# A change to a kernel

A Trainium2 kernel in Tile. Each change is traced through the code before it is run; then its result is given, and at the end why.

## The inputs

From the reference program:

~~~python
kernel_name = 'mk_gnn_ffn_d1_gnn_r16_c94e8f'
~~~

The reference program's inputs, by name, type and shape:

~~~text
x: float32 [3125, 768]
src: int32 [50000]
dst: int32 [50000]
L0_gnn_W1: float32 [768, 768]
L0_gnn_a_src1: float32 [8, 96]
L0_gnn_a_dst1: float32 [8, 96]
L0_gnn_b1: float32 [768]
L0_gnn_W2: float32 [768, 768]
L0_gnn_a_src2: float32 [1, 768]
L0_gnn_a_dst2: float32 [1, 768]
L0_gnn_b2: float32 [768]
L0_ffn_router_w: float32 [8, 768]
L0_ffn_probe_w: float32 [24, 768]
L0_ffn_router_emb: float32 [8, 24]
L0_ffn_fatigue: float32 [8]
L0_ffn_energy: float32 [8]
L0_ffn_w_fast1: float32 [8, 768, 192]
L0_ffn_w_slow1: float32 [8, 768, 192]
L0_ffn_h_fast1: float32 [8, 768, 192]
L0_ffn_m_gate1: float32 [8]
L0_ffn_b1: float32 [8, 192]
L0_ffn_w_fast2: float32 [8, 192, 768]
L0_ffn_w_slow2: float32 [8, 192, 768]
L0_ffn_h_fast2: float32 [8, 192, 768]
L0_ffn_m_gate2: float32 [8]
L0_ffn_b2: float32 [8, 768]
~~~

## The kernel

This version passes the check below. Parts that the changes do not touch are left out, as marked.

~~~python
import math
from contextlib import ExitStack
import numpy as np
import concourse.bass as bass
import concourse.tile as tile
from concourse import mybir
F32 = mybir.dt.float32
F16 = mybir.dt.float16
BF = mybir.dt.bfloat16
I32 = mybir.dt.int32
AF = mybir.ActivationFunctionType
OP = mybir.AluOpType
AX = mybir.AxisListType
PSUM = bass.MemoryType.PSUM
DRAM = bass.MemoryType.DRAM
N = 3125
C = 768
E = 50000
NT = 25
NP = NT * 128
NB = 49
ET = 9
EC = 391
EP = 51456
LO = [0, 0, 8, 16, 24, 32, 40, 40, 40]
WIN = 24
RW = 16 + 2 * C
GW = RW + 32
H1 = 8
# ... lines 30 to 37 stand in the diff
def constants():
    p = np.arange(128)
    c16 = np.zeros((128, 128 + 64 + ET * WIN + 128 + 128 + MT), np.float16)
    c16[:, :128] = np.eye(128)
    c16[:, 128:192] = np.arange(64)
    o = 192 + ET * WIN
    c16[:, 192:o] = (np.array(LO)[:, None] + np.arange(WIN)).reshape(-1)
    c16[:, o:o + 128] = p[:, None] < p[None, :]
    c16[:, o + 128:o + 256] = p
    c16[:, o + 256:] = np.arange(MT)
    c32 = np.zeros((128, 128 + 126 + 126 + 8 + 2 + MT + NT), np.float32)
    c32[:, :128] = np.eye(128)
    j = np.arange(126)
    c32[:, 128:254] = 64 * (j // ET)
    c32[:, 254:380] = np.array(LO)[j % ET]
    c32[:, 380:388] = np.arange(8)
    c32[:, 388] = 128 - p
    c32[:, 389] = p < N - 128 * (NT - 1)
    c32[:, 390:390 + MT] = np.arange(MT)
    c32[:, 390 + MT:] = 31 - np.arange(NT)
    return {"c16": c16, "c32": c32}
class K:
    pass
def build(tc, a, upto=99):
    nc = tc.nc
    V, A, T, G, SY = nc.vector, nc.scalar, nc.tensor, nc.gpsimd, nc.sync
    es = ExitStack()
    with es:
        per = es.enter_context(tc.tile_pool(name="per", bufs=1))
        dram = es.enter_context(tc.tile_pool(name="dram", bufs=1, space=DRAM))
        pstack = es.enter_context(ExitStack())
        gnn = pstack.enter_context(tc.tile_pool(name="gnn", bufs=1, side="right"))
        def dtile(name, shape, dt):
            if name in a:
                return a[name]
            return dram.tile(shape, dt, name=name)
        tab1 = dtile("tab1", [NP, RW // 2], I32)
        tab2 = dtile("tab2", [NP, RW // 2], I32)
        c16 = per.tile([128, 448 + ET * WIN + MT], F16)
        SY.dma_start(c16, a["c16"])
        c32 = per.tile([128, 390 + MT + NT], F32)
        SY.dma_start(c32, a["c32"])
        idh = c16[:, 0:128]
        iota64 = c16[:, 128:192]
        iwin = c16[:, 192:192 + ET * WIN].rearrange("p (t d) -> p t d", t=ET)
        o = 192 + ET * WIN
        tril = c16[:, o:o + 128]
        iota128 = c16[:, o + 128:o + 256]
        iota56h = c16[:, o + 256:]
        idf = c32[:, 0:128]
        iota8 = c32[:, 380:388]
        iota56 = c32[:, 390:390 + MT]
        NFL = 256
        flg = per.tile([128, 2, NFL], F32)
        V.memset(flg, 0.0)
        nflag = [0, 0]
        def flag(kind=0):
            nflag[kind] += 1
            return flg[:, kind, nflag[kind] - 1:nflag[kind]]
        idx = gnn.tile([128, NB * ET], I32)
        drel = gnn.tile([128, NB * ET], F16)
        alall = gnn.tile([128, NT, 16], F32)
        aldm = gnn.tile([128, NB, 2, 2, 16], F16)
        V.memset(aldm, 0.0)
        ones = per.tile([128, 128], F16)
        V.memset(ones, 1.0)
        w2h = gnn.tile([128, 6, C], F16)
        w2l = gnn.tile([128, 6, C], F16)
        v2 = gnn.tile([96, 8, 4], F16)
        rwh = gnn.tile([128, 6, 2, RR], F16)
        w1d = dram.tile([8, 128, W1W], F16, name="w1d")
        w2d = dram.tile([8, 97, W2W], F16, name="w2d")
        tab3 = dtile("tab3", [NP, C], I32)
        rt = per.tile([128, NT, RR], F32)
        rf = per.tile([128, 6, RR], F32)
        b1c = gnn.tile([96, H1], F32)
        SY.dma_start(b1c, a["b1"].rearrange("(h p) -> p h", h=H1))
        lnb = gnn.tile([128, 1], F32)
        V.memset(lnb, 14 * math.log(2.0))
        def rsqrt(out, var, t, scale, eps=1e-5):
# ... lines 118 to 211 left out
        with ExitStack() as p1:
# ... lines 213 to 263 left out
            def prep_w1(k):
# ... lines 265 to 267 left out
                for j in range(2):
                    tm = sb.tile([128, C], F32, name="tm")
                    (V, G)[j].tensor_tensor(tm, w1r[k], avec[:, j], op=OP.mult)
# ... lines 271 to 281 left out
            cnt = one.tile([128, NB + 1], F32)
            cnth = one.tile([128, NB + 1], F16)
            cjunk = one.tile([128, EC], F16)
            stf = one.tile([128, NB + 1], F32)
            sti = one.tile([128, NB + 1], I32)
# ... lines 287 to 291 left out
            def starts():
                V.tensor_copy(cnth, cnt)
                ps = pp.tile([128, NB + 1], F32, name="misc")
# ... lines 295 to 297 left out
                d = one.tile([128, NB], F32)
                V.tensor_tensor(d, stf[:, 1:], stf[:, :NB], op=OP.subtract)
# ... lines 300 to 353 left out
            def moe1(e):
# ... lines 355 to 357 left out
                G.tensor_tensor(r[0], r[0], r[2], op=OP.add)
# ... lines 359 to 363 left out
                SY.dma_start(w1d[e][:, 0:W1W - 192], o.rearrange("p k l c -> p (k l c)"))
            def moe2(e):
# ... lines 366 to 370 left out
                G.tensor_tensor(r[0][0:96], r[0][0:96], r[2][0:96], op=OP.add)
# ... lines 372 to 376 left out
                SY.dma_start(w2d[e], o.rearrange("p k l c -> p (k l c)"))
            def moe_bias():
# ... lines 379 to 385 left out
                G.memset(br, 0.0)
# ... lines 387 to 389 left out
                SY.dma_start(w1d.rearrange("e p c -> p e c")[:, :, W1W - 192:], br)
# ... lines 391 to 443 left out
            for i in range(NT):
# ... lines 445 to 453 left out
                if i < 7:
                    counts(7 * i, min(7 * i + 7, NB))
                if i == 7:
                    counts(NB, NB + 1)
# ... lines 458 to 462 left out
                if 10 <= i < 20:
                    for b in range(5 * (i - 10), min(NB, 5 * (i - 9))):
# ... lines 465 to 511 left out
        for j in range(3):
            g = big[:, j * ET * GW:(j + 1) * ET * GW].rearrange("p (t c) -> p t c", t=ET)
            G.memset(g[:, :, RW:], 0.0)
            GB.append(g)
        w2s = big[0:97, 0:8 * W2W].rearrange("p (e c) -> p e c", e=8)
        w1s = big[:, 8 * W2W:].rearrange("p (e c) -> p e c", e=8)
# ... lines 518 to 521 left out
        for j in range(2):
            r = mid.tile([128, 3, 2, H1], BF, name=f"rd{j}")
            V.memset(r, 0.0)
            RD.append(r)
        later = [[] for _ in range(5)]
        def layer(lp, pp, tab, H, aldm, smm, epi, bg=None, last=None):
# ... lines 528 to 531 left out
            def gather(b, t):
                G.indirect_dma_start(out=GB[b % 3][:, t, 0:RW].bitcast(I32), out_offset=None, in_=tab,
                                     in_offset=bass.IndirectOffsetOnAxis(ap=idx[:, ET * b + t:ET * b + t + 1], axis=0))
            def oh(b):
                OH[b] = lp.tile([128, ET + 1, 64], F16, name="oh", bufs=4)
                V.tensor_tensor(OH[b][:, :ET], iota64[:, None, :].to_broadcast([128, ET, 64]),
                                drel[:, ET * b:ET * b + ET, None].to_broadcast([128, ET, 64]), op=OP.is_equal)
                V.memset(OH[b][:, ET], 0.0)
            def tr(b):
                pt = pp.tile([128, 5, 128], F16, name="pt")
                for j in range(5):
                    T.transpose(pt[:, j, :], OH[b][:, 2 * j:2 * j + 2, :], idh)
                OT[b] = lp.tile([128, 5, 128], F16, name="oT", bufs=3)
                A.activation(OT[b], pt, AF.Copy)
            def ex(b):
                EE[b] = pp.tile([128, 512], F32, name="erz", bufs=2)
                e = EE[b][:, 0:10 * NCH].rearrange("p (j q n) -> p j (q n)", j=5, q=2)
                for j in range(5):
                    for hl in range(2):
                        T.matmul(e[:, j, :], OT[b][:, j, :], aldm[:, b, hl].rearrange("p q n -> p (q n)"),
                                 start=(hl == 0), stop=(hl == 1))
            def wt1(b):
                e = EE[b][:, 0:10 * NCH].rearrange("p (t n) -> p t n", n=NCH)[:, 0:ET]
                g = GB[b % 3][:, :, 0:2 * H].bitcast(F32)
                wk = AL[b] = K()
                u = lp.tile([128, ET, H], F32, name="u")
                V.tensor_tensor(u, e[:, :, 0:H], g, op=OP.add)
                V.scalar_tensor_tensor(u, u, 0.2, u, op0=OP.mult, op1=OP.max)
                V.tensor_tensor(u, u, e[:, :, H:], op=OP.subtract)
                wk.w = lp.tile([128, ET, H], F32, name="w")
                A.activation(wk.w, u, AF.Exp, bias=lnb, scale=2.0 ** -6)
                wk.mk = lp.tile([128, ET, WIN], mybir.dt.int16, name="mk")
                V.tensor_tensor(wk.mk, iwin, drel[:, ET * b:ET * b + ET, None].to_broadcast([128, ET, WIN]),
                                op=OP.is_equal)
                V.tensor_scalar(wk.w, wk.w, 2.0 ** 15, None, op0=OP.min)
                wk.h = lp.tile([128, 2, ET, H], F16, name="wh")
                A.activation(wk.h[:, 0], wk.w, AF.Copy)
                V.tensor_scalar(wk.mk, wk.mk, -1.0, None, op0=OP.mult)
                V.tensor_tensor(wk.h[:, 1], wk.w, wk.h[:, 0], op=OP.subtract)
            def zz(b):
                z = EE[b][:, 400:400 + H]
                wk = AL[b]
                for t in range(ET):
                    for hl in range(2):
                        T.matmul(z, OH[b][:, t:t + 2, :].rearrange("p t d -> p (t d)"), wk.h[:, hl, t, :],
                                 start=(t == 0 and hl == 0), stop=(t == ET - 1 and hl == 1))
            def wt2(b):
                z = EE[b][0:64, 400:400 + H]
                zc = lp.tile([64, H], F32, name="zc")
                V.tensor_scalar(zc, z, 1e-30, None, op0=OP.max)
                V.reciprocal(zc, zc)
                rd = RD[b % 2]
                rb = rd[0:64, :, 0, 0:H]
                V.tensor_copy(rb[:, 0], zc)
                V.tensor_tensor(zc, zc, rb[:, 0], op=OP.subtract)
                V.tensor_copy(rb[:, 1], zc)
                V.tensor_tensor(rb[:, 2], zc, rb[:, 1], op=OP.subtract)
                A.activation(rd[64:128, :, 1, 0:H], rb, AF.Copy)
            def rr(b):
                r = EE[b][:, 320:320 + 10 * H].rearrange("p (j q n) -> p j q n", j=5, q=2)
                for j in range(5):
                    for s in range(3):
                        T.matmul(r[:, j], OT[b][:, j, :], RD[b % 2][:, s, :, 0:H], start=(s == 0), stop=(s == 2))
            def wt3(b):
                r = EE[b][:, 320:320 + 10 * H].rearrange("p (t n) -> p t n", n=H)[:, 0:ET]
                wk = AL[b]
                wk.al = lp.tile([128, ET, H], F32, name="al")
                V.scalar_tensor_tensor(wk.al, wk.w, 2.0 ** 14, r, op0=OP.mult, op1=OP.mult)
                wk.ap = lp.tile([128, ET, 2, H, 2], F16, name="ap")
                A.activation(wk.ap[:, :, 0], wk.al[:, :, :, None].to_broadcast([128, ET, H, 2]), AF.Copy)
            def wt4(b):
                wk = AL[b]
                V.tensor_tensor(wk.ap[:, :, 1], wk.al[:, :, :, None].to_broadcast([128, ET, H, 2]), wk.ap[:, :, 0],
                                op=OP.subtract)
                S[b] = lp.tile([128, ET, 2, H, WIN], F16, name="S")
                V.tensor_tensor(
                    S[b].bitcast(I32).rearrange("p t l h d -> p t (l h) d"),
                    wk.mk.bitcast(I32)[:, :, None, :].to_broadcast([128, ET, 2 * H, WIN // 2]),
                    wk.ap.bitcast(I32).rearrange("p t l h d -> p t (l h) d").to_broadcast([128, ET, 2 * H, WIN // 2]),
                    op=OP.bitwise_and)
            with tc.manual_schedule():
                for b in range(3):
                    for t in range(ET):
                        gather(b, t)
# ... lines 616 to 621 stand in the diff
                    if on(1):
# ... lines 623 to 628 stand in the diff
                        for t in range(0, 4):
                            smm(it, t, S[it])
                            if on(3):
                                gather(it + 3, t)
                    some(2, 1)
                    if on(1):
                        zz(it + 1)
                    if on(3):
                        oh(it + 3)
                    some(0, 1)
                    some(2, 1)
                    if on(1):
                        wt2(it + 1)
                        rr(it + 1)
                    if on(0):
                        for t in range(4, ET):
                            smm(it, t, S[it])
                            if on(3):
                                gather(it + 3, t)
                    some(1, 1)
                    if on(1):
                        wt3(it + 1)
                        wt4(it + 1)
                    some(1, 4)
                    some(3, 3)
                    if on(2):
                        ex(it + 2)
# ... lines 656 to 663 stand in the diff
                    todo = [list(x) for x in later]
                    for x in later:
                        x.clear()
                    def step(n):
                        for f in todo[n]:
                            f()
                        steps[n]()
                    if on(1):
                        wt1(it + 1)
                    step(0)
                    if on(0):
                        for t in range(0, 4):
                            smm(it, t, S[it])
                            if on(3):
                                gather(it + 3, t)
                    if on(1):
                        zz(it + 1)
                    if on(0):
                        for t in range(4, 7):
                            smm(it, t, S[it])
                            if on(3):
                                gather(it + 3, t)
                    if on(3):
                        oh(it + 3)
                    if on(1):
                        wt2(it + 1)
                        rr(it + 1)
                    step(1)
                    if on(1):
                        wt3(it + 1)
                    if on(0):
                        for t in range(7, ET):
                            smm(it, t, S[it])
                            if on(3):
                                gather(it + 3, t)
                    step(2)
                    if on(1):
                        wt4(it + 1)
                    step(3)
                    if on(2):
                        ex(it + 2)
                    if on(3):
                        tr(it + 3)
                    step(4)
        al2 = mid.tile([128, NT, 2], F32)
        with ExitStack() as l1:
            lp = l1.enter_context(tc.tile_pool(name="l1", bufs=2))
            pp = l1.enter_context(tc.tile_pool(name="l1p", bufs=1, space=PSUM))
            Y, VH, VL = {}, {}, {}
            def smm1(b, t, S):
                if t == 0:
                    Y[b] = pp.tile([128, H1, 2, 64], F32, name="Y", bufs=2)
                y, g, lo = Y[b], GB[b % 3], LO[t]
                for h in range(H1):
                    c = 16 + D1 * h
                    T.matmul(y[:, h, :, lo:lo + WIN], g[:, t, c:c + 128], S[:, t, :, h, :],
                             start=(t == 0 and h % 4 == 0), stop=False, skip_group_check=True)
                    T.matmul(y[:, h, 0, lo:lo + WIN], g[:, t, c + C:c + C + 128], S[:, t, 0, h, :],
                             start=False, stop=(t == ET - 1), skip_group_check=True)
            def epi1(b):
                y = Y.pop(b)
                i, par = divmod(b, 2)
                q = K()
                def s0():
                    q.a = lp.tile([96, H1, 64], F32, name="ea")
                    for h in range(H1):
                        A.activation(q.a[:, h], y[0:96, h, 0], AF.Identity, bias=b1c[:, h:h + 1], scale=2.0 ** -20)
                def s1():
                    V.scalar_tensor_tensor(q.a, y[0:96, :, 1], 2.0 ** -20, q.a, op0=OP.mult, op1=OP.add)
                    q.e = lp.tile([96, H1, 64], F32, name="ee")
                    A.activation(q.e, q.a, AF.Exp)
                def s2():
                    V.tensor_scalar(q.a, q.a, 0.0, -1.0, op0=OP.max, op1=OP.add)
                def s3():
                    V.scalar_tensor_tensor(q.a, q.e, 1.0, q.a, op0=OP.min, op1=OP.add)
                    if par == 0:
                        VH[i] = lp.tile([96, H1, 128], F16, name="vh")
                        VL[i] = lp.tile([96, H1, 128], F16, name="vl")
                        if b == NB - 1:
                            V.memset(VH[i], 0.0)
# ... lines 744 to 748 left out
                def s4():
                    if par == 0 and b < NB - 1:
# ... lines 751 to 772 left out
                    later[1].append(lo)
                    later[3].append(fin)
                return [s0, s1, s2, s3, s4]
            layer(lp, pp, tab1, H1, aldm, smm1, epi1)
        def drive(gen, bg):
            def run():
                try:
                    bg[next(gen)].append(run)
# ... lines 781 to 784 left out
        for ph in range(2):
            m = (MA, MT - MA)[ph]
# ... lines 787 to 791 left out
            LS.append(q)
        def lists(one, bank, ph):
            n, m, L = (PA, NT)[ph], (MA, MT - MA)[ph], LS[ph]
# ... lines 795 to 822 left out
            while d < n + 1:
# ... lines 824 to 844 left out
            if ph == 0:
                V.tensor_scalar(rse, ts, -1.0, float(MA), op0=OP.mult, op1=OP.add)
# ... lines 847 to 898 left out
                                slt[:, n0:n0 + w, None].to_broadcast([128, w, m]), op=OP.is_equal)
                V.tensor_tensor(om[:, 0:w], oe[:, 0:w, None, :].to_broadcast([128, w, 4, m]),
                                vx[:, n0:n0 + w, :, None].to_broadcast([128, w, 4, m]), op=OP.mult)
                yield 2
                acc = bank()[:, 0:4 * m]
                for x in range(w):
                    T.matmul(acc, op_[:, x], om[:, x].rearrange("p a b -> p (a b)"), start=(x == 0), stop=(x == w - 1))
                yield 3
                af = ac.rearrange("p a b -> p (a b)")
                if n0 == 0:
                    V.tensor_copy(af, acc)
                else:
                    V.tensor_tensor(af, af, acc, op=OP.add)
            R = NP if ph else 128 * PA
            V.scalar_tensor_tensor(ac[:, 0], ac[:, 0], 128.0, ac[:, 1], op0=OP.mult, op1=OP.add)
            V.tensor_scalar(L.idm, ac[:, 0], -1.0, 4096.0, op0=OP.mult, op1=OP.add)
            V.tensor_scalar(ac[:, 0], ac[:, 0], float(4096 - R + 1), None, op0=OP.max)
            V.tensor_scalar(L.idg, ac[:, 0], -1.0, 4096.0, op0=OP.mult, op1=OP.add)
            V.tensor_tensor(L.gs, ac[:, 2], ac[:, 3], op=OP.add)
            V.tensor_scalar(L.gs, L.gs, 2.0 ** -24, None, op0=OP.mult)
        alm2 = mid.tile([128, NB, 2, 2, 2], F16)
        V.memset(alm2, 0.0)
        with ExitStack() as l2:
            one = l2.enter_context(tc.tile_pool(name="l2c", bufs=1))
            pp = l2.enter_context(tc.tile_pool(name="l2q", bufs=1, space=PSUM))
            mx = one.tile([128, 2], F32)
            M2 = one.tile([128, 2], F32)
            V.tensor_reduce(mx[:, 0:1], al2[:, :, 0], op=OP.max, axis=AX.X)
            V.tensor_reduce(mx[:, 1:2], al2[:, :, 0], op=OP.min, axis=AX.X)
            V.tensor_scalar(mx[:, 1:2], mx[:, 1:2], -1.0, None, op0=OP.mult)
            colmax(one, pp, M2, mx, 2)
            V.tensor_tensor(mx[:, 0:1], M2[:, 0:1], M2[:, 1:2], op=OP.add)
            V.tensor_scalar(flag(1), mx[:, 0:1], 64.0 * 11.0, None, op0=OP.is_gt)
            alm = one.tile([128, NT, 2], F32)
            almh = one.tile([128, 2, NT, 2], F16)
            V.tensor_copy(alm[:, :, 0], al2[:, :, 1])
            V.tensor_scalar(alm[:, :, 1], al2[:, :, 1], M2[:, 0:1], None, op0=OP.add)
            V.scalar_tensor_tensor(alm[:, :, 1], alm[:, :, 1], 0.2, alm[:, :, 1], op0=OP.mult, op1=OP.max)
            V.tensor_copy(almh[:, 0], alm)
            V.scalar_tensor_tensor(almh[:, 1], alm, 1.0, almh[:, 0], op0=OP.mult, op1=OP.subtract, accum_out=flag())
            for hl in range(2):
                for par in range(2):
                    for q in range(2):
                        nb = NT - par
                        (SY, A)[hl].dma_start(alm2[64 * q:64 * q + 64, par::2, hl, q, :],
                                              almh[64 * par:64 * par + 64, hl, 0:nb, :])
        out = a["out"]
        with ExitStack() as l2:
            lp = l2.enter_context(tc.tile_pool(name="l2", bufs=2))
            one = l2.enter_context(tc.tile_pool(name="l2d", bufs=1))
            pp = l2.enter_context(tc.tile_pool(name="l2p", bufs=1, space=PSUM))
            b2b = one.tile([128, C], F32)
            t = a["b2"]
            A.dma_start(b2b, bass.AP(tensor=t.tensor, offset=t.offset, ap=[[0, 128], [1, C]]))
            tn2 = one.tile([128, 3, 5], F32)
            mv2 = one.tile([128, NT, 2], F32)
            rs2 = one.tile([128, NT], F32)
            nm2 = one.tile([128, NT], F32)
            Y, YH, YL, XB = {}, {}, {}, {}
            def smm2(b, t, S):
                if t == 0:
                    Y[b] = pp.tile([128, 6, 64], F32, name="Y", bufs=2)
                y, g, lo = Y[b], GB[b % 3], LO[t]
                for k in range(6):
                    c = 16 + 128 * k
                    for j, (cc, hl) in enumerate(((c, 0), (c, 1), (c + C, 0))):
                        T.matmul(y[:, k, lo:lo + WIN], g[:, t, cc:cc + 128], S[:, t, hl, 0, :],
                                 start=(t == 0 and k == 0 and j == 0), stop=(t == ET - 1 and j == 2),
                                 skip_group_check=True)
            bg = [[], [], [], []]
            LG = 3
            Q = {}
            def pair(i):
                q = Q[i] = K()
                def w2mm(k0):
                    if k0 == 0:
                        q.ps = pp.tile([128, 1024], F32, name="X")
                    for k in range(k0, k0 + 3):
                        for j, (y, w) in enumerate(((YH[i], w2h), (YH[i], w2l), (YL[i], w2h))):
                            for n0, n1 in ((0, 512), (512, C)):
# ... lines 979 to 985 stand in the diff
                    SY.dma_start(out[128 * i:128 * i + 128, :], q.x)
                    bg[1].append(stats)
                def stats():
                    st = lp.tile([128, 2, 6], F32, name="st")
                    V.bn_stats(st[:, 0], q.x[:, 0:384])
                    V.bn_stats(st[:, 1], q.x[:, 384:768])
                    V.bn_aggr(mv2[:, i], st)
                    if (i % LG == LG - 1 and i < 21) or i in (22, 23, 24):
                        g = i // LG * LG if i < 23 else i
                        rsqrt(rs2[:, g:i + 1], mv2[:, g:i + 1, 1], tn2, 16.0)
                        V.scalar_tensor_tensor(nm2[:, g:i + 1], mv2[:, g:i + 1, 0], -1.0, rs2[:, g:i + 1],
                                               op0=OP.mult, op1=OP.mult)
                        for j in range(g, i + 1):
                            bg[1].append(Q[j].ln)
                            bg[1].append(Q[j].lo)
                def ln():
                    q.n = lp.tile([128, C], F32, name="xn")
                    A.activation(q.n, q.x, AF.Identity, scale=rs2[:, i:i + 1], bias=nm2[:, i:i + 1])
                    q.t = lp.tile([128, 2 * C], F16, name="xr", bufs=3)
                    A.activation(q.t[:, 0:C], q.n, AF.Copy)
                def lo():
                    V.tensor_tensor(q.t[:, C:], q.n, q.t[:, 0:C], op=OP.subtract)
                    SY.dma_start(tab3[128 * i:128 * i + 128, :], q.t.bitcast(I32))
                    q.T = lp.tile([128, 12, 128], F16, name="xT")
                    bg[2].append(lambda: tr(0))
                    bg[2].append(lambda: tr(6))
                    bg[2].append(rtr)
                q.ln, q.lo = ln, lo
                def tr(k0):
                    pt = pp.tile([128, 6, 128], F16, name="pt")
                    for k in range(6):
                        T.transpose(pt[:, k, :], q.t[:, 128 * (k0 + k):128 * (k0 + k) + 128], idh)
                    A.activation(q.T[:, k0:k0 + 6], pt, AF.Copy)
                def rtr():
                    r = pp.tile([128, 512], F32, name="rt")
                    for k in range(6):
                        for j, (xl, hl) in enumerate(((0, 0), (0, 1), (6, 0))):
                            T.matmul(r[:, 0:RR], q.T[:, k + xl, :], rwh[:, k, hl], start=(k == 0 and j == 0),
                                     stop=(k == 5 and j == 2))
                    A.activation(rt[:, i], r[:, 0:RR], AF.Copy)
                    if i == PA - 1:
                        bg[3].append(drive(first(), bg))
                bg[0].append(lambda: w2mm(0))
                bg[0].append(lambda: w2mm(3))
            def epi2(b):
                y = Y.pop(b)
                i, par = divmod(b, 2)
                s = slice(64 * par, 64 * par + 64)
                if par == 0:
                    YH[i] = lp.tile([128, 6, 128], F16, name="yh")
                    YL[i] = lp.tile([128, 6, 128], F16, name="yl")
                    XB[i] = lp.tile([128, C], F32, name="xb")
                    SY.dma_start(XB[i], a["x"][128 * i:128 * i + 128, :])
                    if b == NB - 1:
                        V.memset(YH[i], 0.0)
                        V.memset(YL[i], 0.0)
                A.activation(YH[i][:, :, s], y, AF.Copy, scale=2.0 ** -14)
                def lo():
                    V.scalar_tensor_tensor(YL[i][:, :, s], y, 2.0 ** -14, YH[i][:, :, s], op0=OP.mult,
                                           op1=OP.subtract, accum_out=flag())
                    if par == 0:
                        bg[1].append(lambda: V.tensor_tensor(XB[i], XB[i], b2b, op=OP.add))
                    if par == 1 or b == NB - 1:
                        pair(i)
                bg[1].insert(0, lo)
            q3 = one.tile([128, NT, 24], F32)
            tn3 = one.tile([128, 3, NT], F32)
            gn = route_const(mid, tn3, q3)
            def first():
                yield from route_part(one, rt, gn, tn3, q3, roh, rgt, 0, PA)
                yield from lists(one, lambda: pp.tile([128, 512], F32, name="rt"), 0)
# ... lines 1057 to 1065 stand in the diff
        if "d_al2" in a:
            SY.dma_start(a["d_al2"], al2)
            SY.dma_start(a["d_flg2"], flg.rearrange("p a b -> p (a b)"))
        if upto == 2:
            return
        if upto == 3:
            return
        pstack.close()
        with ExitStack() as m:
            one = m.enter_context(tc.tile_pool(name="moc", bufs=1))
            sb = m.enter_context(tc.tile_pool(name="mo", bufs=2))
            pp = m.enter_context(tc.tile_pool(name="mop", bufs=1, space=PSUM))
            on16 = one.tile([128, 128], F16)
            G.memset(on16, 0.0)
            G.memset(on16[0:1], 16.0)
            G.memset(on16[32:33], 16.0)
            HT, S1 = [], []
            for j in range(2):
                h = one.tile([97, 2, 2, 128], F16, name=f"HT{j}")
                G.memset(h, 0.0)
                G.memset(h[96:97, 0, 0], 64.0)
                HT.append(h)
            for j in range(3):
                h = one.tile([128, W1W + 32], F16, name=f"S1{j}")
                G.memset(h[:, W1W:], 0.0)
                S1.append(h)
            yp = pp.tile([128, 2, C], F32, name="yp")
            q3 = one.tile([128, NT, 24], F32)
            tn3 = one.tile([128, 3, NT], F32)
            XG, S2, XT2 = {}, {}, {}
            def lst(t):
                return (LS[0], t, 128 * PA) if t < MA else (LS[1], t - MA, NP)
            def gather(t):
                L, u, R = lst(t)
                XG[t] = sb.tile([128, 2 * C], F16, name="xg", bufs=7)
                G.indirect_dma_start(out=XG[t].bitcast(I32), out_offset=None, in_=tab3[0:R],
                                     in_offset=bass.IndirectOffsetOnAxis(ap=L.idg[:, u:u + 1], axis=0))
            def stage(t):
                L, u, R = lst(t)
                S2[t] = sb.tile([97, W2W], F16, name="s2", bufs=4)
                r = V.value_load(L.ei[0:1, u:u + 1], min_val=0, max_val=7)
                V.tensor_copy(S1[t % 3][:, 0:W1W], w1s[:, bass.ds(r, 1), :].rearrange("p a b -> p (a b)"))
                V.tensor_copy(S2[t], w2s[:, bass.ds(r, 1), :].rearrange("p a b -> p (a b)"))
            def tr(t):
                pt = pp.tile([128, 16, 128], F16, name="pt")
                xg = XG.pop(t)
                for k in range(12):
                    T.transpose(pt[:, k + (2 if k > 5 else 0), :], xg[:, 128 * k:128 * k + 128], idh)
                XT2[t] = sb.tile([128, 12, 128], F16, name="xT")
                A.activation(XT2[t][:, 0:6], pt[:, 0:6], AF.Copy)
                A.activation(XT2[t][:, 6:12], pt[:, 8:14], AF.Copy)
            def mm1(t):
                hp = pp.tile([128, 2, 256], F32, name="hp", bufs=2)
                s1, xT = S1[t % 3], XT2.pop(t)
                for c in range(2):
                    for k in range(6):
                        for j, (hl, xl) in enumerate(((0, 0), (0, 6), (1, 0))):
                            o = (2 * k + hl) * 192 + 96 * c
                            T.matmul(hp[:, c, 0:128], s1[:, o:o + 128], xT[:, k + xl, :], start=(k == 0 and j == 0),
                                     stop=False)
                    o = 12 * 192 + 96 * c
                    T.matmul(hp[:, c, 0:128], s1[:, o:o + 128], on16, start=False, stop=True)
                rl = sb.tile([96, 2, 128], F32, name="rl")
                A.activation(rl, hp[0:96, :, 0:128], AF.Relu, scale=2.0 ** -9)
                hq = sb.tile([96, 2, 128], F32, name="hq")
                V.tensor_tensor(hq, rl, rl, op=OP.mult)
                ht = HT[t % 2]
                A.activation(ht[0:96, 0], hq, AF.Copy)
                V.scalar_tensor_tensor(ht[0:96, 1], hq, 1.0, ht[0:96, 0], op0=OP.mult, op1=OP.subtract,
                                       accum_out=flag()[0:96])
            def mm2(t):
                L, u, R = lst(t)
                y, ht, s2 = yp[:, t % 2], HT[t % 2], S2.pop(t)
                cs = ((0, 512), (512, C)) if t % 2 == 0 else ((0, 256), (256, C))
                for c in range(2):
                    for j, (hl, wl) in enumerate(((0, 0), (0, 1), (1, 0))):
                        for n0, n1 in cs:
                            o = (2 * c + wl) * C
                            T.matmul(y[:, n0:n1], ht[:, hl, c, :], s2[:, o + n0:o + n1], start=(c == 0 and j == 0),
                                     stop=(c == 1 and j == 2))
                ys = sb.tile([128, C], F32, name="ys", bufs=4)
                A.activation(ys, y, AF.Copy, scale=L.gs[:, u:u + 1])
                G.indirect_dma_start(out=out[0:R], out_offset=bass.IndirectOffsetOnAxis(ap=L.idm[:, u:u + 1], axis=0),
                                     in_=ys, in_offset=None, compute_op=OP.add, bounds_check=R - 1, oob_is_err=False)
            def second():
                yield from route_part(one, rt, gn, tn3, q3, roh, rgt, PA, NT)
                yield from lists(one, lambda: pp.tile([128, 512], F32, name="rt"), 1)
            with tc.manual_schedule():
                bg = [[], [], [], []]
                bg[3].append(drive(second(), bg))
                for t in range(-6, MT):
                    on = lambda d: 0 <= t + d < MT
                    def more(n):
                        for _ in range(n):
                            for k in (2, 3):
                                if bg[k]:
                                    bg[k].pop(0)()
                                    break
                    if on(6):
                        if t + 6 == MA:
# ... lines 1166 to 1198 left out
def slow(tc, a, dram, c16, c32, rf, route, rsqrt):
    nc = tc.nc
    V, A, T, G, SY = nc.vector, nc.scalar, nc.tensor, nc.gpsimd, nc.sync
# ... lines 1202 to 1263 left out
    def gat(H, bias, last):
        D = C // H
        with ExitStack() as m:
# ... lines 1267 to 1274 left out
            with tc.For_i(0, NT, 1) as b:
# ... lines 1276 to 1278 left out
                with tc.For_i(0, EC, 1) as t:
# ... lines 1280 to 1288 left out
                    G.indirect_dma_start(out=g, out_offset=None, in_=sh,
                                         in_offset=bass.IndirectOffsetOnAxis(ap=ix[:, 0], axis=0))
                    dd = sb.tile([128, 8], F32, name="dd")
                    G.indirect_dma_start(out=dd, out_offset=None, in_=sd,
# ... lines 1293 to 1468 left out
~~~

## The check

Each version is built for the chip and then run in the instruction-level simulator with its race detector on. The run must end, and the outputs must be finite and agree with the reference within bounds. A version can fail by a data race, a semaphore race, a deadlock, NaN or inf, wrong values, a read of memory that it has not written, or a refusal by the build. The simulator fills memory that was never written with NaN and refuses most reads of bytes that still belong to an earlier tile. Tile gives a tile its slot at its first write; tiles of one tag take their slots in the order in which the code first writes them, while other ready work may be reordered; a deadlock over slots is found when the kernel is built. The race detector takes semaphore waits and drains, with what follows from them, as order. Queue order serves between TensorE's matmuls and transposes, except in the row-tile case below; on another engine it does not order a compute instruction's write after an earlier compute instruction's read, whatever the distance. It also counts as data races, when nothing orders them, two engines on one PSUM bank and 32-partition quadrant, reads included; two matmuls from different row tiles of one tiling mode into one bank and quadrant; and two Pool instructions in which different Q7 cores both read or both write the same 16 partitions, the cores being counted from each operand's start partition. A wait on an engine's compute instruction covers its earlier compute instructions. Most reads of SBUF or PSUM bytes last written under another tensor's name are refused, padding included.

## Change 1, to the kernel above

~~~diff
--- before.py
+++ after.py
@@ -30,8 +30,8 @@
 D1 = 96
 CAP = ET * 128
 MT = 56
-PA = 16
-MA = 25
+PA = 15
+MA = -(-(256 * PA - 8 * 127) // 128)
 W1W = 6 * 2 * 192 + 192
 W2W = 4 * C
 RR = 41
@@ -616,6 +616,10 @@
                 for it in range(-3, NB + 2 if bg else -3):
                     on = lambda d: 0 <= it + d < NB
                     def some(k, n):
+                        if it in (NB - 2, NB - 1):
+                            if k != 1:
+                                return
+                            n = 1
                         while bg[k] and n > 0:
                             bg[k].pop(0)()
                             n -= 1
@@ -623,6 +627,10 @@
                         wt1(it + 1)
                     if it == NB:
                         last()
+                        while bg[0] or bg[1]:
+                            some(0, 2)
+                            some(1, 1)
+                            some(2, 3)
                     if on(-1):
                         epi(it - 1)
                     if on(0):
@@ -656,8 +664,9 @@
                     if on(3):
                         tr(it + 3)
                 while bg and any(bg):
-                    for k in range(4):
-                        some(k, 1)
+                    for k in (0, 0, 1, 2, 2, 2, 3):
+                        if bg[k]:
+                            bg[k].pop(0)()
                 for it in range(-3, -3 if bg else NB + 4):
                     on = lambda d: 0 <= it + d < NB
                     steps = epi(it - 1) if on(-1) else [lambda: None] * 5
@@ -979,7 +988,7 @@
                                 T.matmul(q.ps[:, n0:n1], y[:, k, :], w[:, k, n0:n1], start=(k == 0 and j == 0),
                                          stop=(k == 5 and j == 2))
                     if k0 == 3:
-                        bg[1].append(x1)
+                        bg[1].insert(0, x1)
                 def x1():
                     q.x = lp.tile([128, C], F32, name="x1", bufs=LG + 2)
                     V.scalar_tensor_tensor(q.x, q.ps[:, 0:C], 2.0 ** -14, XB.pop(i), op0=OP.mult, op1=OP.add)
@@ -1057,9 +1066,9 @@
             def last():
                 for e, w in [(0, 1), (5, 2), (6, 2), (7, 2)] + [(e, 1) for e in range(1, 8)] + [(e, 2) for e in range(5)]:
                     if w == 1:
-                        A.dma_start(w1s[:, e], w1d[e])
+                        G.dma_start(w1s[:, e], w1d[e])
                     else:
-                        A.dma_start(w2s[:, e], w2d[e])
+                        G.dma_start(w2s[:, e], w2d[e])
             layer(lp, pp, tab2, 1, alm2, smm2, epi2, bg, last)
         if "d_rt" in a:
             SY.dma_start(a["d_rt"], rt)
~~~

### Trace

1. The hunks, in order.
- `PA` goes from 16 to 15, and `MA` becomes a formula. Both size `tab3[0:R]`, `out[0:R]`, the lists `LS` and the trigger `i == PA - 1`.
- `some` is throttled in trips 47 and 48 (NB = 49) to `bg[1]` only, one item per call.
- At `it == NB`, a loop after `last()` drains `bg[0]` and `bg[1]`, with `bg[2]` alongside. It touches tags X, x1, st, xn, xr, xT, pt and rt.
- The final drain order becomes (0, 0, 1, 2, 2, 2, 3).
- `x1` goes to the front of `bg[1]`. It touches PSUM tag X (bufs 1), `XB` and `out`.
- The weight loads into `w1s` and `w2s` (views of `big`) are issued from G instead of A.

2. The constant. 256·15 − 1016 = 2824, and 2824/128 = 22.06, so MA = 23. With PA = 16 the formula gives 3080/128 = 24.06, rounded up to 25, the old value. The formula 256·PA − 8·127 fits two routed entries per token less eight part-filled expert tiles, so 23 tiles can always be filled. The second phase grows from m = 31 to m = 33. `acc = bank()[:, 0:4 * m]` is 132 fp32 columns of a 512-column bank. `iota56` has 56 columns, which covers 33. With R = 1920, `float(4096 - R + 1)` = 2177 and `idg` ≤ 1919, inside `tab3[0:1920]`. The list code (lines 795 to 898) is left out.

3. Does `first()` read unwritten `rt`? It is queued in `rtr` under `if i == PA - 1`, after the write of `rt[:, 14]`. `bg[2]` is popped from the front and filled in pair order, so `rtr` 0 to 13 are already traced. `tab3` rows 0 to 1919 are written by `lo` of pairs 0 to 14, each of which precedes its own `rtr`.

4. Steady state of `bg[1]`. A normal trip has capacity 1 + 4 items. `epi2(it-1)` inserts the epilogue `lo` at the front, ahead of the calls. `pair(i)` is queued by `lo` of block 2i+1 in trip 2i+2, after that trip's `some(0, 1)`. So `w2mm(0)` runs in trip 2i+3 and `w2mm(3)` in trip 2i+4. The order of `x1` against the `XB + b2b` add matters, since `x1` pops `XB[i]`. The add is appended in trip 2i+1 and must run before trip 2i+4. For i = 21 the queue in trip 43 holds at most a few items. In trip 44, `x1(20)`, `lo(43)` and `stats(20)` run, which queues ln/lo for 18 to 20 (six items), and two of them run. The add for 21 ran in trip 43, ahead of these.

5. Trips 45 to 48 by hand.
- Trip 45: `w2mm(21,0)`. Then lo(44), ln19, lo19, ln20, lo20. Left: [add22].
- Trip 46: `w2mm(21,3)`. Then x1(21), lo(45) (which queues pair 22), add22, stats21. i = 21 fails `i < 21`, so no group is queued. Left: empty.
- Trip 47 (throttled): lo(46), then add23. `bg[0]` = [w22a, w22b].
- Trip 48 (throttled): lo(47) queues pair 23. `bg[0]` = [w22a, w22b, w23a, w23b], and `bg[1]` is empty.
The throttle drops no item, because `return` comes before any pop.

6. The new loop in trip 49, where `some` is unthrottled.
- Round 1: w22a, w22b, x1(22).
- Round 2: w23a, w23b, x1(23). The queue was [stats22] and `x1` jumps ahead of it.
Could X of pair 23 be written before `x1(22)` reads the single slot? Round 1 traces `x1(22)` before round 2 allocates X, and the front insertion guarantees it. add23 ran in trip 47, so `XB[23]` is still in the dict when it is needed.
- Rounds 3 onward: stats22 (g = 21, queues ln21, lo21, ln22, lo22), stats23 (g = 23), then ln21 to lo23.
`stats22` reads `mv2[:, 21:23]`, written in trip 46 and in this step.

7. Slots in that loop.
- x1 has 5 slots. Tiles 21, 22 and 23 are live, and 18 to 20 were released by `ln` in trips 44 and 45.
- xr has 3 slots. Tile 21 reuses the slot of 18, whose `tr` must already be traced. `bg[2]` received tr, tr, rtr of 18 in trip 44 and of 19 and 20 in trip 45. It pops two per unthrottled trip, any work queued by `first()` included. The remaining backlog is under ten items, and rounds 1 to 4 pop twelve before ln21 in round 5.
- xT has 2 slots and is assigned at first write in `tr(0)`. In FIFO order `rtr(i)` precedes `tr(i+2, 0)`.
- After lo21, the same round's `some(2, 3)` runs all three of its items.
No tile waits on a release traced later.

8. Block 48. `epi2(48)` follows the loop. yh, yl and xb of pair 24 (bufs 2) reuse the slots of pair 22, which `w2mm(22)` and `x1(22)` released in round 1. Y(48) was written in trip 48 while Y(47) was live, which uses both slots. In trip 49, `some(0, 1)` finds nothing. `some(1, 1)` runs lo(48), which appends add24 and queues pair 24. `some(1, 4)` runs add24. In trip 50, w24a runs. In the final drain the first 0 runs w24b and inserts x1(24), the second 0 finds an empty queue, and the 1 runs x1(24) after add24. Then stats, ln, lo, tr, tr and rtr follow in order.

9. The rt and pt banks. `first()` starts once rtr14 runs, near trip 40. It advances up to three steps per trip on `bg[3]` plus its yields to `bg[2]`. Could a `rtr` take the single rt slot between the `acc` matmuls and their read? After the matmuls comes `yield 3`, so the read sits in `bg[3]`. The new loop never pops `bg[3]`, but it does pop `rtr`. If `first()` were parked there at trip 46, rtr would wait on a read traced later, while the following A work waits behind it. In trip 46, `some(3, 3)` is the last call, and `first()` has had about six trips of steps. Its remaining length lies in left-out lines. A parked read is a V instruction traced after V work (lo22) that depends on A work queued behind rtr's copy, so a cycle is possible if it stops exactly at that yield. Each `some(3, 3)` runs at most three steps, fewer if the generator yields 2 and leaves `bg[3]` empty, and it consumes a pending `yield 3` first. The new loop's `some(2, 3)` could still run the matmul step and park it there.

10. The G loads. `w1d` and `w2d` are F16, matching the views of `big`, and a plain DMA from GpSimd is legal. The writes overlay GB slots read by `smm` of blocks 46 to 48, all traced before trip 49. Tile adds the write-after-read waits on whichever engine issues the DMA. The G neighbours are gathers, last issued in trip 45. Each load has 97 or 128 rows of contiguous bytes (4992 B and 6144 B), so the descriptor count is small.

11. Weighing. The printed lines show no unordered access, no stale dict pop and no certain slot cycle. The open risk is a deadlock on tag rt if `first()` is unfinished at trip 49, which depends on unseen step counts. The riskiest new access is `w2mm(23)` reusing X directly after pair 22, closed by `bg[1].insert(0, x1)`. The forecast is a pass, with a deadlock as the next most likely result.

Verdict before the run: it passes the check (chance of passing: 66 in 100).

### Result

The version passed the check.

## Why change 1 passed

A near version deadlocked:

~~~text
DeadlockException: Deadlock detected!
Tile xr_33427 (needed by I-33428, InstActivation from kernel.py::1013) is waiting for a slot of tag 'xr' (without tag= or offset=, a tile's tag is its name) of pool 'l2' (bufs=3); all of that tag's slots are held by xr_32525, xr_33395, xr_33402.
If the tiles on a line above must be live at the same time, raise bufs= for their tag or give some of them another tag.
  line 1473, in kernel: with tile.TileContext(nc) as tc:
~~~

From that version to this one:

~~~diff
--- before.py
+++ after.py
@@ -631,4 +631,5 @@
                             some(0, 2)
                             some(1, 1)
+                            some(2, 3)
                     if on(-1):
                         epi(it - 1)
@@ -664,5 +665,5 @@
                         tr(it + 3)
                 while bg and any(bg):
-                    for k in range(4):
+                    for k in (0, 0, 1, 2, 2, 2, 3):
                         if bg[k]:
                             bg[k].pop(0)()
@@ -988,5 +989,5 @@
                                          stop=(k == 5 and j == 2))
                     if k0 == 3:
-                        bg[1].append(x1)
+                        bg[1].insert(0, x1)
                 def x1():
                     q.x = lp.tile([128, C], F32, name="x1", bufs=LG + 2)
~~~

Tag xr has 3 slots (`q.t = lp.tile([128, 2 * C], F16, name="xr", bufs=3)`). `ln` writes it first, and its last readers are the transposes in `tr(0)` and `tr(6)`, which `lo` queues on `bg[2]`.

The throttled trips leave pairs 22 and 23 waiting, so the loop at `it == NB` traces ln21, ln22 and ln23 close together. `some(2, 3)` in that loop pops each pair's tr, tr, rtr in the same round as its `lo`, so a slot's readers come before a later `ln` asks for it.

The near version lacks that line. Nothing pops `bg[2]` in the loop, so an older xr with untraced `tr` stays held while ln21, ln22 and ln23 ask for three more slots. Its message shows an InstActivation at line 1013, the Copy into `q.t[:, 0:C]` in `ln`, needing xr_33427 while xr_32525, xr_33395 and xr_33402 hold all slots. The ids suggest one older tile plus pairs 21 and 22, with 23 waiting.

The rule comes from the message and the check: a tile waits for a slot of its tag, and a fourth tile under `bufs=3` deadlocks when none of the three holders can be released before its first write. Before the change a group of three `ln` also came within two trips, but `some(2, 1)` popped `bg[2]` twice in every trip. The near version's build gave no program, so no chip was reached.

The trace in hindsight. Step 7 decided it: it counted the 3 xr slots and credited `some(2, 3)`.

Step 9 is false in "near trip 40" and "about six trips". Pair 14 is queued in trip 30, `stats` queues its group near trip 32, and `rtr` 14 runs in trip 37, leaving `first()` ten trips, 37 to 46.

Step 5 followed the new order correctly. Steps 2 and 9 rested on left-out list code, and step 7's backlog "under ten items" was a guess. The pass settles the doubt on tag rt: no slot cycle arose at the build.

To carry over. When a drain loop is added to hand-ordered work queues under `tc.manual_schedule()`, count for each tag how many tiles the loop first writes. Check that the loop also pops the queue that holds their last readers before `bufs` is exceeded.
